# A change to a kernel

A Trainium2 kernel in raw Bass. Each change is traced through the code before it is run; then its result is given, and at the end why.

## The inputs

The reference program's inputs, by name, type and shape:

~~~text
x: float32 [16, 64, 512]
ctx_1024: float32 [16, 1601, 512]
L0_xattn_Wq: float32 [512, 512]
L0_xattn_bq: float32 [512]
L0_xattn_Wkv: float32 [512, 1024]
L0_xattn_bkv: float32 [1024]
L0_xattn_Wout: float32 [512, 512]
L0_xattn_bout: float32 [512]
L0_attn_Wq: float32 [512, 512]
L0_attn_Wk: float32 [512, 512]
L0_attn_Wv: float32 [512, 512]
L0_attn_Wo: float32 [512, 512]
L0_ffn_w1: float32 [8, 2048, 512]
L0_ffn_w2: float32 [8, 512, 1024]
L0_ffn_router_w: float32 [8, 512]
~~~

## The kernel

This version passes the check below. Parts that the changes do not touch are left out, as marked.

~~~python
# ... lines 1 to 4 stand in the diff
F32R = mybir.dt.float32r
U32 = mybir.dt.uint32
I32 = mybir.dt.int32
ALU = mybir.AluOpType
ACT = mybir.ActivationFunctionType
AX = mybir.AxisListType
P = 128
B, LQ, D = 16, 64, 512
# ... lines 13 to 17 left out
NT = B * LQ
TT = NT // P
# ... lines 20 to 26 left out
CHUNK_MAX = CHUNK_W[-1]
TAIL = LC - (JT - 1) * P
E, INTER = 8, 1024
IT = INTER // P
# ... lines 31 to 43 stand in the diff
X_STORES = 16 * (TT + SPARE // P)
ZERO_PIECES = -(-(E * REGION + BLOCK) // (ZERO_ROWS * (B - 1)))
SCRATCH = 4096
WC = 2
# ... lines 48 to 61 left out
LAST_OF_CHUNK = [max(n for n, u in enumerate(UNITS) if u[1] == c) for c in range(CHUNKS)]
# ... lines 63 to 67 left out
START_LAST_OF_CHUNK = [max(n for n, u in enumerate(START) if u[1] == c) for c in range(CHUNKS)]
START_K_WHOLE = [START.index(("K", LAST, p // 2)) for p in range(PAIRS)]
FIRST_SCORES = NU - 3
K_WHOLE = [UNITS.index(("K", CHUNKS - 1, p // 2)) for p in range(PAIRS)]
def pair_of_unit(n):
    return next(p for p in range(PAIRS) if n in sum(AT[p], []))
def positive(value):
    return not isinstance(value, int) or value > 0
def build(nc, x, ctx, wq, bq, wk, wv, bk, bv, wout, bout, lwq, lwk, lwv, lwo, router, w1, w2, out):
    q_parts = nc.dram_tensor("q_parts", (2, D, NT), F32, kind="Internal").ap()
    attn_t = nc.dram_tensor("attn_t", (D, NT), F32, kind="Internal").ap()
    inv_t = nc.dram_tensor("inv_t", (B, PAIRS, 2, LQ), F32, kind="Internal").ap()
    rows_in = nc.dram_tensor("rows_in", ((B - 1) * ZERO_PIECES * ZERO_ROWS, D), F32, kind="Internal").ap()
    slips = nc.dram_tensor("slips", (E * REGION + BLOCK, 2), U32, kind="Internal").ap()
# ... lines 82 to 87 left out
def cross_attention(nc, ident, x, ctx, wq, bq, wk, wv, bk, bv, q_parts, attn_t, inv_t, rows_in):
    with ExitStack() as mem:
        def sb(name, shape, dt=F32):
            return mem.enter_context(nc.sbuf_tensor(name, shape, dt))
# ... lines 92 to 128 left out
        xn_t = v_room[:, 0:DT * NT].rearrange("p (t n) -> p t n", t=DT)
        wk_raw = v_room[:, DT * NT:DT * (NT + D)].rearrange("p (t d) -> p t d", t=DT)
# ... lines 131 to 146 left out
        q_stored = [[sem(f"q_{part}_stored{i}") for i in range(2)] for part in ("hi", "lo")]
# ... lines 148 to 189 left out
        def later(b, par, p, steps):
            if p + steps < PAIRS:
                return b, par, p + steps
            return None if isinstance(b, int) and b == B - 1 else (b + 1, 1 - par, p + steps - PAIRS)
        def splits_at(b, p, kv):
            found = []
            for c in range(CHUNKS):
# ... lines 197 to 199 left out
                if kv and free_at == PAIRS and p == 0 and not (isinstance(b, int) and b == 0):
# ... lines 201 to 203 left out
        def _(sp):
# ... lines 205 to 271 left out
            for n in range(NQ):
# ... lines 273 to 275 left out
                for part, (done, buf) in enumerate(((q_hi_done, q_hi), (q_lo_done, q_lo))):
                    sp.wait_ge(done, n + 1)
                    sp.dma_start(q_parts[part, g * P:(g + 1) * P, half * BANK:(half + 1) * BANK],
                                 buf[n % 2].bitcast(F32)).then_inc(q_stored[part][n % 2], 16)
            for part in range(2):
                for i in range(2):
                    sp.wait_ge(q_stored[part][i], NQ // 2 * 16)
# ... lines 283 to 292 left out
        def _(pool):
            def split_ctx(b, c, ks):
# ... lines 295 to 299 left out
                nc.gpsimd.tensor_tensor(ctx_lo[c % 2][:, 0:w], ctx_raw[c % 2][:, 0:w],
                                        ctx_hi[c % 2][:, 0:w].bitcast(F32), ALU.subtract).then_inc(ctx_lo_done, 1)
# ... lines 302 to 310 left out
            def batch(b, par, kv):
                chunks = CHUNKS * (b + 1) + (2 if isinstance(b, int) and b == 0 else 1)
                for p in range(PAIRS):
# ... lines 314 to 318 left out
                    nc.gpsimd.tensor_tensor(v_parts[:, :, 1, :], v[par][:, :, 64 * p:64 * p + 64],
                                            v_parts[:, :, 0, :].bitcast(F32), ALU.subtract).then_inc(v_lo_done, 1)
# ... lines 321 to 344 left out
        def _(dve):
# ... lines 346 to 364 left out
            def outputs(n, p):
# ... lines 366 to 370 left out
                nc.vector.tensor_tensor(o_mid[:], ps_o[0:64, 0], o_low[:], ALU.add).then_inc(o_step, 1)
                dve.wait_ge(o_step, 2 * n + 2)
                nc.vector.tensor_tensor(o_t[64 * s:64 * s + 64, g, :], ps_o[0:64, 1], o_mid[:], ALU.add).then_inc(o_done, 1)
            def divide(batches):
# ... lines 375 to 378 left out
                nc.vector.tensor_tensor(both, both, rows_inv, ALU.mult).then_inc(o_scaled, 1)
# ... lines 380 to 382 left out
            def guard(n, p):
                q = p % 2
                dve.wait_ge(scores_done, n + 1)
                nc.vector.tensor_reduce(row_max[:, q:q + 1], ps_s[:, S0:S0 + LC], AX.X, ALU.max).then_inc(max_done, 1)
# ... lines 387 to 394 left out
            def rest(n, g, kv):
                m, k, j = rows(TG[g][0]), len(TG[g]), TG[g][0]
                dve.wait_ge(pt_hi_done, n * NG + g + 1)
                nc.vector.tensor_tensor(probs_t[0:m, j:j + k, 1, :], ps_turned[kv][g][0:m, 0:k, :],
                                        probs_t[0:m, j:j + k, 0, :].bitcast(F32), ALU.subtract).then_inc(pt_lo_done, 1)
# ... lines 400 to 428 left out
            def rest_of_values():
                dve.wait_ge(w_hi_done, DT + 1)
                nc.vector.tensor_tensor(wv_lo[:], wv_raw, wv_hi[:].bitcast(F32), ALU.subtract).then_inc(w_lo_done, 1)
            def norm_x():
# ... lines 433 to 438 left out
                nc.vector.tensor_scalar(std[:], mean_var[:, :, 1], LN_EPS, None, ALU.add).then_inc(var_done, 1)
# ... lines 440 to 442 left out
                for t in range(TT):
                    nc.vector.tensor_scalar(xs[:, t, :], xs[:, t, :], mean_var[:, t, 0:1], rstd[:, t:t + 1],
                                            ALU.subtract, ALU.mult).then_inc(xn_done, 1)
            def rest_of_query(n):
# ... lines 447 to 449 left out
                nc.vector.scalar_tensor_tensor(
                    out=q_lo[n % 2], in0=ps_s[:, n % 4 * BANK:(n % 4 + 1) * BANK], scalar=bq_sb[:, n // 2:n // 2 + 1],
                    in1=q_hi[n % 2].bitcast(F32), op0=ALU.add, op1=ALU.subtract).then_inc(q_lo_done, 1)
# ... lines 453 to 455 left out
            nc.vector.tensor_tensor(ctx_lo[0][:, 0:DT * CHUNK_W[0]], ctx_raw[0][:, 0:DT * CHUNK_W[0]],
                                    ctx_hi[0][:, 0:DT * CHUNK_W[0]].bitcast(F32), ALU.subtract).then_inc(ctx_lo_done, 1)
# ... lines 458 to 676 left out
class Tail:
    def __init__(self, nc, mem):
        def sb(name, shape, dt=F32):
            return mem.enter_context(nc.sbuf_tensor(name, shape, dt))
# ... lines 681 to 713 left out
        room("block_room", [(f"kv_blocks{i}", [P, DT, 2, P + DT], F32) for i in range(2)],
             [(f"{n}{i}", [P, BLOCK], F32) for n in ("silu", "y") for i in range(2)])
        room("att_room", [(f"att{i}", [P, D], F32) for i in range(2)] + [(f"att_t{i}", [P, DT, P], F32) for i in range(2)],
             [("down", [P, RB, D], F32)])
# ... lines 718 to 729 left out
def finish_rows(nc, eng, m, r, then, sems):
# ... lines 731 to 733 left out
    nc.vector.tensor_scalar(m.xn[:, r, :], m.x2[:, r, :], m.mean_var[:, r, 0:1], m.rstd[:, r:r + 1],
                            ALU.subtract, ALU.mult).then_inc(xn_done, 1)
def start_rows(nc, eng, m, t, source_ready, then, sems):
# ... lines 737 to 740 left out
    nc.vector.tensor_scalar(m.std[:, t:t + 1], m.mean_var[:, t, 1:2], LN_EPS, None, ALU.add).then_inc(var_done, 1)
SPLIT = ("lwq", "lwk", "lwv")
def output_projection(nc, ident, m, x, attn_t, wout, bout, lwq, lwk, lwv, lwo, router):
    with ExitStack() as stage:
# ... lines 745 to 762 left out
        def _(sp):
            sp.dma_start(wout_sb[:], wout.rearrange("(t p) n -> p t n", p=P)).then_inc(w_loaded["wout"], 16)
            for i in range(4):
                part = slice(i * NT // 4, (i + 1) * NT // 4)
                sp.dma_start(o_t[:, :, part], attn_t.rearrange("(g p) n -> p g n", p=P)[:, :, part]
# ... lines 768 to 793 left out
        def _(pool):
            for i, name in enumerate(SPLIT):
                pool.wait_ge(w_hi_done, i + 1)
                nc.gpsimd.tensor_tensor(m.at[name + "_lo"][:], w_raw[name], m.at[name + "_hi"][:].bitcast(F32),
                                        ALU.subtract).then_inc(w_lo_done, 1)
        @block.vector
        def _(dve):
            steps = [0]
            def then(ins):
                steps[0] += 1
                ins.then_inc(step, 1)
                dve.wait_ge(step, steps[0])
            def add_bias(t):
                dve.wait_ge(x_loaded[t // 2], 16)
                nc.vector.tensor_tensor(xs[:, t, :], xs[:, t, :], m.bout_sb[:], ALU.add).then_inc(x_biased, 1)
            def ready(t):
# ... lines 810 to 813 left out
                nc.vector.tensor_tensor(m.x2[:, t, :], ps[t % 2][:], xs[:, t, :], ALU.add).then_inc(x_added, 1)
# ... lines 815 to 818 left out
            for t in range(TT + 3):
                if t <= TT:
                    norm_rows(nc, dve, m, t, ready, then, norm_sems)
                if t >= 3:
                    r = t - 3
                    dve.wait_ge(xn_hi_done, r + 1)
                    nc.vector.tensor_tensor(xn_lo[:, :, r * P:(r + 1) * P],
                                            ps[2 + r % 2][:].rearrange("p (k c) -> p k c", k=DT),
                                            xn_hi[:, :, r * P:(r + 1) * P].bitcast(F32), ALU.subtract
# ... lines 828 to 849 left out
def attend_route_and_experts(nc, ident, m, rows_in, slips, w1, w2, out):
    with ExitStack() as mem:
        def sb(name, shape, dt=F32):
            return mem.enter_context(nc.sbuf_tensor(name, shape, dt))
# ... lines 854 to 872 left out
        before = sb("before", [P, P], F32R)
        ones = sb("ones", [P, P], F32R)
        region_base = sb("region_base", [P, E])
        limit = sb("limit", [P, E, REGION_BLOCKS])
        slot_no = sb("slot_no", [P, E])
# ... lines 878 to 883 stand in the diff
        last_row = sb("last_row", [P, 1])
        two_pairs = sb("two_pairs", [P, 1])
        pair_from = sb("pair_from", [P, PAIRS_MAX])
# ... lines 887 to 897 left out
        over = sb("over", [P, E, REGION_BLOCKS - 1])
        up_to = sb("up_to", [P, E, E])
        end = sb("end", [P, E])
        past = sb("past", [P, EXTRA, E - 1])
        skip = sb("skip", [P, E - 1])
        slot_f = sb("slot_f", [P, E - 1 + EXTRA])
        row_f = sb("row_f", [P, E - 1 + EXTRA])
        pair_f = sb("pair_f", [P, PAIRS_MAX])
        pairs_f = sb("pairs_f", [P, 1])
        slot_expert = sb("slot_expert", [1, E - 1 + EXTRA], I32)
        slot_row = sb("slot_row", [1, E - 1 + EXTRA], I32)
# ... lines 909 to 911 left out
        counts = sb("counts", [P, E])
# ... lines 913 to 920 left out
        w2_hi, w2_lo, y_hi, y_lo, down = (m.at[n] for n in ("w2_hi", "w2_lo", "y_hi", "y_lo", "down"))
# ... lines 922 to 926 left out
        slot_slips = [sb(f"slot_slips{i}", [P, RB, 2], U32) for i in range(2)]
        ps_pair = [mem.enter_context(nc.psum_tensor(f"ps_pair{i}", [P, 2, BANK], F32)) for i in range(2)]
        ps_one = [mem.enter_context(nc.psum_tensor(f"ps_one{i}", [P, BANK], F32)) for i in range(4)]
        ps_kv, ps_heads = ps_pair
        ps_v, ps_ks, ps_proj, ps_turn = ps_one
        ps_up, ps_d = ps_pair, ps_one[0:RB]
        ps_r = ps_turn[:].rearrange("p (k c) -> p k c", k=DT)
        first_turned = [bank[:].rearrange("p (k c) -> p k c", k=DT) for bank in (ps_v, ps_proj, ps_turn)]
        def turned_rows(s, r):
            return first_turned[r] if isinstance(s, int) and s == 0 else ps_r
# ... lines 937 to 948 left out
        pool_consts, rank_consts = sem("pool_consts"), sem("rank_consts")
# ... lines 950 to 956 left out
        x_stored, added, marked = sem("x_stored"), sem("added"), sem("marked")
# ... lines 958 to 963 left out
        up_done, silu_done, y_done, y_hi_done, y_lo_done = sem("up"), sem("silu"), sem("y"), sem("y_hi"), sem("y_lo")
        parts_done, down_free = sem("down_parts"), sem("down_free")
# ... lines 966 to 973 left out
        def over_slots(engine, slot):
            for k in range(E - 1):
                slot(k, k % 2, False, WIDTH[k])
            engine.wait_ge(tables_done, 5)
            pairs = engine.value_load(slot_pairs[0:1, 0:1], min_val=0, max_val=PAIRS_MAX)
            with engine.Fori(0, PAIRS_MAX) as i:
                with engine.If(i < pairs):
                    slot(i * 2 + E - 1, 1, False, BLOCK)
                    slot(i * 2 + E, 0, False, BLOCK)
            slot(pairs * 2 + E - 1, 1, True, WIDTH[E - 1])
            return pairs * 2 + E - 1
        def is_first(s):
            return isinstance(s, int) and s == 0
        @block.sync
        def _(sp):
            def load_rows(s):
                if positive(s):
                    sp.wait_ge(tables_done, 5)
                    sp.wait_ge(rows_turned, s * RB)
                row = sp.value_load(slot_row[0:1, bass.ds(s, 1)], min_val=0, max_val=E * REGION)
                sp.dma_start(rows[:], rows_in[bass.ds(row, BLOCK), :].rearrange("(r p) d -> p r d", p=P)
                             ).then_inc(rows_loaded, 16)
            def load_slips(s, par):
                if is_first(s):
# ... lines 998 to 1005 stand in the diff
                if is_first(s):
                    sp.wait_ge(tables_done, 1)
                e = sp.value_load(slot_expert[0:1, bass.ds(s, 1)], min_val=0, max_val=E - 1)
                for u in range(IT):
# ... lines 1010 to 1018 left out
                    if positive(n - RAW + 1):
                        sp.wait_ge(w1_lo_done, n - RAW + 1)
                    sp.dma_start(w1_raw[u % RAW][:], w1[bass.ds(e, 1), u].rearrange(
# ... lines 1022 to 1026 left out
            for t in range(TT):
                sp.wait_ge(x_added, t + 1)
                sp.dma_start(out[t * P:(t + 1) * P, :], x2[:, t, :]).then_inc(x_stored, 16)
                if t < SPARE // P:
                    sp.dma_start(out[NT + t * P:NT + (t + 1) * P, :], x2[:, t, :]).then_inc(x_stored, 16)
            load_slips(over_slots(sp, slot), 1)
            sp.wait_ge(x_stored, X_STORES)
# ... lines 1034 to 1051 stand in the diff
                    nc.gpsimd.tensor_tensor(w2_lo[:, WC * c:WC * c + WC, :], w2_raw[c % 2][:],
# ... lines 1053 to 1059 stand in the diff
                                         (limit, [[REGION, E], [BLOCK, REGION_BLOCKS]], 0)):
                nc.gpsimd.iota(table[:], pattern=pattern, base=base, channel_multiplier=0,
# ... lines 1062 to 1068 stand in the diff
                pool.wait_ge(placed, r + 1)
                for j in range(2):
                    nc.gpsimd.indirect_dma_start(
                        out=rows_in, out_offset=bass.IndirectOffsetOnAxis(ap=place[:, r, j:j + 1], axis=0),
                        in_=xn[:, r, :], in_offset=None).then_inc(dispatched, 16)
            pool.wait_ge(combine_ready, 1)
            pool.wait_ge(spare_stored, 16)
            for r in range(TT):
                for j in range(2):
                    nc.gpsimd.indirect_dma_start(
# ... lines 1079 to 1086 stand in the diff
                n = IT * s + u
                act.wait_ge(w1_loaded[u % RAW], 16 * (s * (IT // RAW) + u // RAW + 1))
                if positive(n - RAW + 1):
                    act.wait_ge(up_done, n - RAW + 1)
                nc.scalar.copy(w1_hi[u % RAW][:], w1_raw[u % RAW][:]).then_inc(w1_hi_done, 1)
            def load_w2(s, e, c):
                k = NW2 * s + c
                if positive(k - 1):
                    act.wait_ge(w2_lo_done, k - 1)
                act.dma_start(w2_raw[c % 2][:], w2[bass.ds(e, 1), c].rearrange(
                    "a p (k n) -> (a p) k n", k=WC)).then_inc(w2_loaded[c % 2], 16)
            def split_w2(s, c):
                act.wait_ge(w2_loaded[c % 2], 16 * (s * (NW2 // 2) + c // 2 + 1))
                if positive(s):
                    act.wait_ge(parts_done, IT * (s - 1) + WC * (c + 1))
                nc.scalar.copy(w2_hi[:, WC * c:WC * c + WC, :], w2_raw[c % 2][:]).then_inc(w2_hi_done, 1)
            def round_y(s, u, width):
                act.wait_ge(y_done, IT * s + u + 1)
                if positive(s):
                    act.wait_ge(parts_done, IT * (s - 1) + u + 1)
                nc.scalar.copy(y_hi[:, u, 0:width], y[u % 2][:, 0:width]).then_inc(y_hi_done, 1)
            def round_rows(s, par, r):
                act.wait_ge(rows_turned, s * RB + r + 1)
                nc.scalar.copy(rows_hi[par][:, :, r * P:(r + 1) * P], turned_rows(s, r)).then_inc(rows_hi_done, 1)
            def weigh_down(s, par, tiles):
# ... lines 1112 to 1121 stand in the diff
                    n = IT * s + u
                    if u == 0 and not first:
                        round_y(s - 1, IT - 1, WIDTH[s - 1] if isinstance(s, int) else BLOCK)
                    if u + AHEAD < IT:
# ... lines 1126 to 1132 left out
                    if u > 0:
                        round_y(s, u - 1, width)
                    act.wait_ge(up_done, n + 1)
                    if positive(n - 1):
                        act.wait_ge(y_done, n - 1)
                    nc.scalar.activation(silu[u % 2][:, 0:width], ps_up[u % 2][:, 0, 0:width], ACT.Silu).then_inc(silu_done, 1)
                    if u == 0:
                        if first:
                            act.wait_ge(tables_done, 1)
                        e = act.value_load(slot_expert[0:1, bass.ds(s, 1)], min_val=0, max_val=E - 1)
                        load_w2(s, e, 0)
                    if u % WC == WC - 1 and u // WC + 1 < NW2:
                        load_w2(s, e, u // WC + 1)
# ... lines 1146 to 1152 stand in the diff
                    act.wait_ge(mapped, n - 1)
                nc.scalar.activation(expo[n % 2][:], low[n % 2][:], ACT.Exp).then_inc(expo_done, 1)
            act.wait_ge(zero_done, 5)
            for t in range(STEPS):
# ... lines 1157 to 1181 left out
                split_w1(0, u)
            for r in range(RB):
                round_rows(0, 0, r)
# ... lines 1185 to 1191 stand in the diff
            def then(ins):
                steps[0] += 1
                ins.then_inc(step, 1)
                dve.wait_ge(step, steps[0])
            def split_w1(s, u):
                dve.wait_ge(w1_hi_done, IT * s + u + 1)
                nc.vector.tensor_tensor(w1_lo[u % RAW][:], w1_raw[u % RAW][:], w1_hi[u % RAW][:].bitcast(F32),
                                        ALU.subtract).then_inc(w1_lo_done, 1)
            def rest_y(s, u, width):
                dve.wait_ge(y_hi_done, IT * s + u + 1)
                nc.vector.tensor_tensor(y_lo[:, u, 0:width], y[u % 2][:, 0:width], y_hi[:, u, 0:width].bitcast(F32),
                                        ALU.subtract).then_inc(y_lo_done, 1)
            def rest_rows(s, par, r):
                dve.wait_ge(rows_hi_done, s * RB + r + 1)
                nc.vector.tensor_tensor(rows_lo[par][:, :, r * P:(r + 1) * P], turned_rows(s, r),
                                        rows_hi[par][:, :, r * P:(r + 1) * P].bitcast(F32), ALU.subtract
                                        ).then_inc(rows_lo_done, 1)
            def by_lane(row):
                return row.unsqueeze(1).to_broadcast([P, E, E])
            def by_row(column):
                return column.unsqueeze(2).to_broadcast([P, E, E])
            def slot_tables():
                dve.wait_ge(totalled, 1)
                then(nc.vector.tensor_copy(counts[:], TOTALS))
                then(nc.vector.tensor_tensor(key[:], counts[:], region_base[:], ALU.subtract))
                then(nc.vector.scalar_tensor_tensor(out=key[:], in0=key[:], scalar=float(E), in1=lane[:],
# ... lines 1218 to 1231 stand in the diff
                then(nc.vector.tensor_reduce(end[:], up_to[:], AX.X, ALU.add))
                then(nc.vector.tensor_scalar(pair_f[:], pair_from[:], end[:, E - 1:E], None, ALU.is_lt))
                then(nc.vector.tensor_reduce(pairs_f[:], pair_f[:], AX.X, ALU.add))
                nc.vector.tensor_copy(slot_pairs[:], pairs_f[0:1, :]).then_inc(tables_done, 1)
                then(nc.vector.tensor_scalar(two_pairs[:], pairs_f[:], 2.0, None, ALU.mult))
                some = slot_no[:, 0:EXTRA]
                then(nc.vector.tensor_tensor(past[:], some.unsqueeze(2).to_broadcast([P, EXTRA, E - 1]),
                                             end[:, 0:E - 1].unsqueeze(1).to_broadcast([P, EXTRA, E - 1]), ALU.is_ge))
                then(nc.vector.tensor_reduce(slot_f[:, E - 1:], past[:], AX.X, ALU.add))
                then(nc.vector.tensor_scalar(is_last[:], some, two_pairs[:, 0:1], None, ALU.is_equal))
                last = sorted_f[:, E - 1:E]
                then(nc.vector.tensor_scalar(to_last[:], slot_f[:, E - 1:], -1.0, last, ALU.mult, ALU.add))
                then(nc.vector.tensor_tensor(to_last[:], to_last[:], is_last[:], ALU.mult))
# ... lines 1245 to 1255 stand in the diff
                then(nc.vector.tensor_scalar(last_row[:], last, float(REGION), None, ALU.mult))
                then(nc.vector.tensor_scalar(to_last[:], extra_row, -1.0, last_row[:, 0:1], ALU.mult, ALU.add))
                then(nc.vector.tensor_tensor(to_last[:], to_last[:], is_last[:], ALU.mult))
                then(nc.vector.tensor_tensor(extra_row, extra_row, to_last[:], ALU.add))
                nc.vector.tensor_copy(slot_row[:, E - 1:], row_f[0:1, E - 1:]).then_inc(tables_done, 1)
            def combine_weights():
                dve.wait_ge(exp_done, 1)
                then(nc.vector.tensor_reduce(total[:], lifted[:, :, 0:E], AX.X, ALU.add))
                then(nc.vector.reciprocal(total[:], total[:]))
                nc.vector.tensor_tensor(slip[:, :, :, 1].bitcast(F32), lifted[:, :, E:E + 2],
                                        total[:].unsqueeze(2).to_broadcast([P, TT, 2]), ALU.mult).then_inc(combine_ready, 1)
            def slot(s, par, last, width):
                for u in range(IT):
                    if u == 0 and not is_first(s):
                        rest_y(s - 1, IT - 1, WIDTH[s - 1] if isinstance(s, int) else BLOCK)
# ... lines 1271 to 1274 left out
                    if u > 0:
                        rest_y(s, u - 1, width)
                    dve.wait_ge(silu_done, IT * s + u + 1)
                    nc.vector.tensor_tensor(y[u % 2][:, 0:width], ps_up[u % 2][:, 1, 0:width], silu[u % 2][:, 0:width], ALU.mult
                                            ).then_inc(y_done, 1)
                    if TURN_ROWS < u <= TURN_ROWS + RB and not last:
# ... lines 1281 to 1292 left out
            for n in range(NF + 1):
# ... lines 1294 to 1297 left out
                    nc.vector.tensor_scalar(low[n % 2][:], ps_map[n % 4], 0.0, None, ALU.min).then_inc(low_done, 1)
                if n >= 1:
                    r = n - 1
# ... lines 1301 to 1307 stand in the diff
            then(nc.vector.tensor_scalar(spare_at[:], spare_at[:], SPARE - 1, NT, ALU.bitwise_and, ALU.bitwise_or))
            nc.vector.memset(spare[:, :, 1], 0).then_inc(spare_made, 1)
            nc.vector.tensor_copy(spare[:, :, 0], spare_at[:]).then_inc(spare_made, 1)
            nc.vector.tensor_scalar(taken_before[:, 0, :], lane[:], float(REGION // P), None, ALU.mult).then_inc(counted, 1)
            def ready(t):
                dve.wait_ge(proj_done, t + 1)
                nc.vector.tensor_tensor(x2[:, t, :], ps_proj[:], x2[:, t, :], ALU.add).then_inc(x_added, 1)
                dve.wait_ge(x_added, t + 1)
            def choose(r):
# ... lines 1317 to 1322 left out
                then(nc.vector.tensor_tensor(picked[:, r], lane[:].unsqueeze(1).to_broadcast([P, 2, E]),
                                             top_f[:, r, :].unsqueeze(2).to_broadcast([P, 2, E]), ALU.is_equal))
                nc.vector.tensor_tensor(chosen[:, r, :], picked[:, r, 0], picked[:, r, 1], ALU.add).then_inc(chosen_done, 1)
                dve.wait_ge(chosen_done, r + 1)
                dve.wait_ge(counted, r + 1)
                nc.vector.tensor_tensor(taken_before[:, r + 1, :], taken_before[:, r, :].bitcast(F32),
                                        chosen[:, r, :].bitcast(F32), ALU.add).then_inc(counted, 1)
            def assign(r):
                dve.wait_ge(ranked, r + 1)
                nc.vector.tensor_tensor(at[:, r], RANKS.unsqueeze(1).to_broadcast([P, 2, E]), picked[:, r], ALU.mult
                                        ).then_inc(ranks_read, 1)
                dve.wait_ge(ranks_read, r + 1)
                then(nc.vector.tensor_reduce(place_f[:, r, :], at[:, r], AX.X, ALU.add))
                nc.vector.tensor_copy(place[:, r, :], place_f[:, r, :]).then_inc(placed, 1)
            dve.wait_ge(consts_done, 1)
            for t in range(STEPS):
# ... lines 1339 to 1345 left out
                if 0 <= r < TT:
# ... lines 1347 to 1349 left out
                    for i in range(2):
                        nc.vector.tensor_tensor(
                            kv_blocks[r % 2][:, 2 * i:2 * i + 2, :, 0:P].rearrange("p g b c -> p (g b) c"), kv_of[i],
                            same_head[:].unsqueeze(1).to_broadcast([P, DT, P]), ALU.mult)
                    nc.vector.tensor_tensor(
                        kv_blocks[r % 2][:, :, :, P:].rearrange("p g b c -> p (g b) c"),
                        head_of[:].unsqueeze(1).to_broadcast([P, 2 * DT, DT]),
                        KEY_SUMS.unsqueeze(2).to_broadcast([P, 2 * DT, DT]), ALU.mult).then_inc(blocks_done, 1)
                r = t - HEADS
                if 0 <= r < TT:
                    dve.wait_ge(heads_done, r + 1)
                    then(nc.vector.tensor_scalar(den[r % 2][:], heads[:, :, :, P:], LIN_EPS, None, ALU.add))
# ... lines 1362 to 1364 left out
                    for i in range(2):
                        last = nc.vector.tensor_tensor(
                            att[r % 2][:, i * 2 * P:(i + 1) * 2 * P].rearrange("p (g h c) -> p g h c", g=2, h=DT),
                            heads[:, i, :, 0:P].rearrange("p g (h c) -> p g h c", h=DT),
                            den[r % 2][:, i].unsqueeze(3).to_broadcast([P, 2, DT, HD]), ALU.mult)
# ... lines 1370 to 1377 left out
            for into, source in ((lifted[:, :, 0:E], logits[:]), (lifted[:, :, E:E + 2], top[:, :, 0:2])):
                nc.vector.tensor_tensor(into, source, top[:, :, 0:1].to_broadcast([P, TT, into.shape[2]]), ALU.subtract
# ... lines 1380 to 1384 left out
            for r in range(RB):
                rest_rows(0, 0, r)
            end_slot = over_slots(dve, slot)
            rest_y(end_slot, IT - 1, WIDTH[-1])
        @block.tensor
        def _(pe):
            def product(to, still, moving):
                for k in range(DT):
                    for i, (a, b) in enumerate(((0, 0), (0, 1), (1, 0))):
                        last = nc.tensor.matmul(to, still[a][:, k, :], moving[b][:, k, :],
                                                start=(k == 0 and i == 0), stop=(k == DT - 1 and i == 2))
                return last
            def turn_rows(s, r):
                if r == 0:
                    pe.wait_ge(rows_loaded, 16 * (s + 1))
                if positive(RB * s + r) and not is_first(s):
                    pe.wait_ge(rows_lo_done, RB * s + r)
# ... lines 1402 to 1404 left out
            def up(s, par, u, width):
                n = IT * s + u
                pe.wait_ge(w1_lo_done, n + 1)
                if u == 0:
                    pe.wait_ge(rows_lo_done, RB * (s + 1))
                if positive(n - 1):
                    pe.wait_ge(y_done, n - 1)
                for side in range(2):
                    for k in range(DT):
                        hi, lo = w1_hi[u % RAW][:, k, side, :], w1_lo[u % RAW][:, k, side, :]
                        for i, (still, moving) in enumerate([(hi, rows_hi[par]), (hi, rows_lo[par]), (lo, rows_hi[par])]):
                            last = nc.tensor.matmul(ps_up[u % 2][:, side, 0:width], still, moving[:, k, 0:width],
                                                    start=(k == 0 and i == 0), stop=(k == DT - 1 and i == 2))
                last.then_inc(up_done, 1)
            def down_part(s, k, tiles):
# ... lines 1420 to 1430 stand in the diff
                r = t - ROUTE
                pe.wait_ge(xnt_done, r + 1)
                pe.wait_ge(blocks_done, sums)
# ... lines 1434 to 1439 left out
            def rank(t):
# ... lines 1441 to 1449 left out
            def slot(s, par, last, width):
                for u in range(IT):
                    up(s, par, u, width)
# ... lines 1453 to 1459 stand in the diff
                if n >= 4:
                    pe.wait_ge(mapped, n - 3)
                if n < TT:
                    dims, part = slice(n // 2 * P, (n // 2 + 1) * P), slice(n % 2 * BANK, (n % 2 + 1) * BANK)
                    last = product(ps_map[n % 4], (w_hi["lwq"][:, :, dims], w_lo["lwq"][:, :, dims]),
                                   (xn_hi[:, :, part], xn_lo[:, :, part]))
                else:
                    part = slice((n - TT) * P, (n - TT + 1) * P)
                    last = product(ps_map[n % 4], (xn_hi[:, :, part], xn_lo[:, :, part]), (w_hi["lwk"], w_lo["lwk"]))
                last.then_inc(made, 1)
            for t in range(STEPS):
                if t < TT:
                    if t >= 1:
                        pe.wait_ge(v_copied, 2 * t)
                    part = slice(t * P, (t + 1) * P)
                    product(ps_v[:], (xn_hi[:, :, part], xn_lo[:, :, part]), (w_hi["lwv"], w_lo["lwv"])
# ... lines 1476 to 1511 left out
                if ROUTE <= t < TT:
                    rank(t)
# ... lines 1514 to 1524 left out
                if t > TT:
                    rank(t - 1)
# ... lines 1527 to 1547 left out
            pe.wait_ge(counted, TT + 1)
            pe.wait_ge(ranks_read, TT)
            nc.tensor.matmul(TOTALS, ones[:], taken_before[:, TT, :], start=True, stop=True).then_inc(totalled, 1)
            for r in range(RB):
# ... lines 1552 to 1558 stand in the diff
    import numpy as np
    import concourse.bacc as bacc
    from concourse.bass_utils import run_bass_kernel_spmd
# ... lines 1562 to 1565 left out
    ctx = np.concatenate([ctx[:, :, :, c * CW:c * CW + CHUNK_W[c]].transpose(0, 2, 1, 3).reshape(B + 1, P, -1)
                          for c in range(CHUNKS)], axis=2)
# ... lines 1568 to 1571 left out
    arrays = {
        "x": np.asarray(x).reshape(NT, D),
# ... lines 1574 to 1585 left out
    args.append(nc.dram_tensor(_OUT, (NT + SPARE, D), F32, kind="ExternalOutput").ap())
# ... lines 1587 to 1589 left out
    return r.results[0][_OUT][:NT].reshape(B, LQ, D)
~~~

## The check

Each version is built for the chip and then run in the instruction-level simulator with its race detector on. The run must end, and the outputs must be finite and agree with the reference within bounds. A version can fail by a data race, a semaphore race, a deadlock, NaN or inf, wrong values, a read of memory that it has not written, or a refusal by the build. The simulator fills memory that was never written with NaN and refuses most reads of bytes that still belong to an earlier tile. The race detector takes semaphore waits and drains, with what follows from them, as order. Queue order serves between TensorE's matmuls and transposes, except in the row-tile case below; on another engine it does not order a compute instruction's write after an earlier compute instruction's read, whatever the distance. It also counts as data races, when nothing orders them, two engines on one PSUM bank and 32-partition quadrant, reads included; two matmuls from different row tiles of one tiling mode into one bank and quadrant; and two Pool instructions in which different Q7 cores both read or both write the same 16 partitions, the cores being counted from each operand's start partition. A wait on an engine's compute instruction covers its earlier compute instructions. Most reads of SBUF or PSUM bytes last written under another tensor's name are refused, padding included.

## Change 1, to the kernel above

~~~diff
--- before.py
+++ after.py
@@ -1,4 +1,5 @@
 from contextlib import ExitStack
+from itertools import product as combinations
 import concourse.bass as bass
 from concourse import mybir
 F32 = mybir.dt.float32
@@ -31,13 +32,29 @@
 BANK = 512
 BLOCK = 384
 RB = BLOCK // P
-WIDTH = [min(BLOCK, -(-(2 * NT // (k + 1)) // 2) * 2) for k in range(E)]
-LAST_RB = -(-WIDTH[-1] // P)
-PAIRS_MAX = (2 * NT // (BLOCK + 1) + 1) // 2
-EXTRA = 2 * PAIRS_MAX + 1
+WIDTH = [320, 320, 288, 288, 256, 192, BLOCK, 128]
+RANK_OF_SLOT = [1, 2, 3, 4, 5, 6, 0, 7]
+def most_extra():
+    by_rank = [WIDTH[RANK_OF_SLOT.index(rank)] for rank in range(E)]
+    most = 0
+    for extra in combinations(range(REGION_BLOCKS), repeat=E):
+        least = [by_rank[rank] + BLOCK * (n - 1) + 1 if n else 0 for rank, n in enumerate(extra)]
+        if sum(max(least[rank:]) for rank in range(E)) <= 2 * NT and max(least) <= NT:
+            most = max(most, sum(extra))
+    return most
+def tile_rows(s):
+    width = WIDTH[s] if isinstance(s, int) else BLOCK
+    return [min(P, width - r * P) for r in range(-(-width // P))]
+def tiles_before(s):
+    if isinstance(s, int):
+        return sum(len(tile_rows(k)) for k in range(s))
+    return s * RB - sum(RB - len(tile_rows(k)) for k in range(E - 1))
+LAST_TILES = tile_rows(E - 1)
 ZERO_W = 256
 ZERO_ROWS = P * ZERO_W // D
 REGION_BLOCKS = -(-NT // BLOCK)
+PAIRS_MAX = (most_extra() + 1) // 2
+EXTRA = 2 * PAIRS_MAX + 1
 REGION = REGION_BLOCKS * BLOCK
 SLIPS = (E * REGION + BLOCK) // P
 SPARE = 512
@@ -878,6 +895,10 @@
         rank_of = sb("rank_of", [P, E])
         key = sb("key", [P, E])
         pairwise = sb("pairwise", [P, E, E])
+        lead = sb("lead", [P, E])
+        width_row = sb("width_row", [P, E])
+        width_of = sb("width_of", [P, E])
+        beyond = sb("beyond", [P, E])
         sorted_f = sb("sorted_f", [P, E])
         is_last = sb("is_last", [P, EXTRA])
         to_last = sb("to_last", [P, EXTRA])
@@ -998,8 +1019,8 @@
                     sp.wait_ge(slips_stored, 16 * 2 * TT)
                     sp.wait_ge(tables_done, 5)
                 row = sp.value_load(slot_row[0:1, bass.ds(s, 1)], min_val=0, max_val=E * REGION)
-                if positive(s - 1):
-                    sp.wait_ge(added, 16 * RB * (s - 1))
+                if positive(s):
+                    sp.wait_ge(added, tiles_before(s) * 16)
                 sp.dma_start(slot_slips[par][:], slips[bass.ds(row, BLOCK), :].rearrange("(r p) c -> p r c", p=P)
                              ).then_inc(slips_loaded, 16)
             def slot(s, par, last, width):
@@ -1034,18 +1055,18 @@
         @block.gpsimd
         def _(pool):
             def add_rows(s, par, tiles):
-                pool.wait_ge(down_free, RB * s + tiles)
+                pool.wait_ge(down_free, tiles_before(s) + len(tiles))
                 if is_first(s):
                     pool.wait_ge(x_stored, X_STORES)
                 else:
-                    pool.wait_ge(added, 16 * RB * s)
+                    pool.wait_ge(added, tiles_before(s) * 16)
                 if positive(s):
                     pool.wait_ge(marked, s)
                 nc.gpsimd.tensor_tensor(added_mark[:], ident[:, 0:1], ident[:, 1:2], ALU.subtract).then_inc(marked, 1)
-                for r in range(tiles):
+                for r, m in enumerate(tiles):
                     nc.gpsimd.indirect_dma_start(
-                        out=out, out_offset=bass.IndirectOffsetOnAxis(ap=slot_slips[par][:, r, 0:1], axis=0),
-                        in_=down[:, r, :], in_offset=None, compute_op=ALU.add).then_inc(added, 16)
+                        out=out, out_offset=bass.IndirectOffsetOnAxis(ap=slot_slips[par][0:m, r, 0:1], axis=0),
+                        in_=down[0:m, r, :], in_offset=None, compute_op=ALU.add).then_inc(added, 16)
             def slot(s, par, last, width):
                 for c in range(NW2):
                     pool.wait_ge(w2_hi_done, NW2 * s + c + 1)
@@ -1053,7 +1074,7 @@
                                             w2_hi[:, WC * c:WC * c + WC, :].bitcast(F32), ALU.subtract
                                             ).then_inc(w2_lo_done, 1)
                 if not is_first(s):
-                    add_rows(s - 1, 1 - par, RB)
+                    add_rows(s - 1, 1 - par, tile_rows(s - 1))
             nc.gpsimd.memset(all_ones[:], 1.0).then_inc(pool_consts, 1)
             for table, pattern, base in ((lane, [[1, E]], 0), (slot_no, [[1, E]], 0),
                                          (pair_from, [[2, PAIRS_MAX]], 0), (region_base, [[REGION, E]], 0),
@@ -1062,7 +1083,9 @@
                                allow_small_or_imprecise_dtypes=True).then_inc(pool_consts, 1)
             nc.gpsimd.iota(spare_at[:], pattern=[[1, SLIPS]], base=0, channel_multiplier=SLIPS).then_inc(pool_consts, 1)
             nc.gpsimd.iota(token[:], pattern=[[P, TT], [0, 2]], base=0, channel_multiplier=1).then_inc(pool_consts, 1)
-            pool.wait_ge(pool_consts, 8)
+            for k in range(E):
+                nc.gpsimd.memset(width_row[:, k:k + 1], float(WIDTH[k])).then_inc(pool_consts, 1)
+            pool.wait_ge(pool_consts, 8 + E)
             nc.gpsimd.affine_select(out=triangle[:], in_=all_ones[:], compare_op=ALU.is_gt, fill=0.0, base=0,
                                     pattern=[[1, P]], channel_multiplier=-1).then_inc(pool_consts, 1)
             for r in range(TT):
@@ -1079,8 +1102,8 @@
                         out=slips, out_offset=bass.IndirectOffsetOnAxis(ap=place[:, r, j:j + 1], axis=0),
                         in_=slip[:, r, j, :], in_offset=None).then_inc(slips_stored, 16)
             last = over_slots(pool, slot)
-            add_rows(last, 1, LAST_RB)
-            pool.wait_ge(added, 16 * (RB * last + LAST_RB))
+            add_rows(last, 1, LAST_TILES)
+            pool.wait_ge(added, (tiles_before(last) + len(LAST_TILES)) * 16)
         @block.scalar
         def _(act):
             def split_w1(s, u):
@@ -1112,10 +1135,10 @@
                 act.wait_ge(parts_done, IT * (s + 1))
                 act.wait_ge(slips_loaded, 16 * (s + 1))
                 if positive(s):
-                    act.wait_ge(added, 16 * RB * s)
-                for r in range(tiles):
-                    nc.scalar.activation(down[:, r, :], ps_d[r][:], ACT.Copy, scale=slot_slips[par][:, r, 1:2].bitcast(F32)
-                                         ).then_inc(down_free, 1)
+                    act.wait_ge(added, tiles_before(s) * 16)
+                for r, m in enumerate(tiles):
+                    nc.scalar.activation(down[0:m, r, :], ps_d[r][0:m, :], ACT.Copy,
+                                         scale=slot_slips[par][0:m, r, 1:2].bitcast(F32)).then_inc(down_free, 1)
             def slot(s, par, last, width):
                 first = is_first(s)
                 for u in range(IT):
@@ -1146,7 +1169,7 @@
                     if TURN_ROWS < u <= TURN_ROWS + RB and not last:
                         round_rows(s + 1, 1 - par, u - TURN_ROWS - 1)
                 if not first:
-                    weigh_down(s - 1, 1 - par, RB)
+                    weigh_down(s - 1, 1 - par, tile_rows(s - 1))
             for n in range(NF):
                 act.wait_ge(low_done, n + 1)
                 if n >= 2:
@@ -1185,7 +1208,7 @@
             end_slot = over_slots(act, slot)
             round_y(end_slot, IT - 1, WIDTH[-1])
             split_w2(end_slot, NW2 - 1)
-            weigh_down(end_slot, 1, LAST_RB)
+            weigh_down(end_slot, 1, LAST_TILES)
         @block.vector
         def _(dve):
             steps = [0]
@@ -1218,14 +1241,23 @@
                                                     op0=ALU.mult, op1=ALU.subtract))
                 then(nc.vector.tensor_tensor(pairwise[:], by_lane(key[:]), by_row(key[:]), ALU.is_gt))
                 then(nc.vector.tensor_reduce(rank_of[:], pairwise[:], AX.X, ALU.add))
+                then(nc.vector.tensor_scalar(lead[:], rank_of[:], 0.0, float(E - 1), ALU.is_equal, ALU.mult))
+                then(nc.vector.scalar_tensor_tensor(out=lead[:], in0=rank_of[:], scalar=-1.0, in1=lead[:],
+                                                    op0=ALU.add, op1=ALU.add))
+                then(nc.vector.tensor_scalar(beyond[:], rank_of[:], float(E - 1), None, ALU.is_equal))
+                then(nc.vector.tensor_tensor(rank_of[:], lead[:], beyond[:], ALU.add))
                 then(nc.vector.tensor_tensor(pairwise[:], by_lane(rank_of[:]), by_row(slot_no[:]), ALU.is_equal))
                 then(nc.vector.tensor_tensor(pairwise[:], pairwise[:], by_lane(lane[:]), ALU.mult))
                 then(nc.vector.tensor_reduce(sorted_f[:], pairwise[:], AX.X, ALU.add))
                 nc.vector.tensor_copy(slot_expert[:, 0:E - 1], sorted_f[0:1, 0:E - 1]).then_inc(tables_done, 1)
                 then(nc.vector.tensor_scalar(row_f[:, 0:E - 1], sorted_f[:, 0:E - 1], float(REGION), None, ALU.mult))
                 nc.vector.tensor_copy(slot_row[:, 0:E - 1], row_f[0:1, 0:E - 1]).then_inc(tables_done, 1)
-                then(nc.vector.tensor_tensor(over[:], counts[:].unsqueeze(2).to_broadcast([P, E, REGION_BLOCKS - 1]),
-                                             limit[:, :, 1:], ALU.is_gt))
+                then(nc.vector.tensor_tensor(pairwise[:], by_row(rank_of[:]), by_lane(slot_no[:]), ALU.is_equal))
+                then(nc.vector.tensor_tensor(pairwise[:], pairwise[:], by_lane(width_row[:]), ALU.mult))
+                then(nc.vector.tensor_reduce(width_of[:], pairwise[:], AX.X, ALU.add))
+                then(nc.vector.tensor_tensor(beyond[:], counts[:], width_of[:], ALU.subtract))
+                then(nc.vector.tensor_tensor(over[:], beyond[:].unsqueeze(2).to_broadcast([P, E, REGION_BLOCKS - 1]),
+                                             limit[:, :, 0:REGION_BLOCKS - 1], ALU.is_gt))
                 then(nc.vector.tensor_reduce(blocks[:], over[:], AX.X, ALU.add))
                 then(nc.vector.tensor_tensor(up_to[:], by_row(lane[:]), by_lane(lane[:]), ALU.is_ge))
                 then(nc.vector.tensor_tensor(up_to[:], up_to[:], by_lane(blocks[:]), ALU.mult))
@@ -1245,11 +1277,13 @@
                 then(nc.vector.tensor_tensor(slot_f[:, E - 1:], slot_f[:, E - 1:], to_last[:], ALU.add))
                 nc.vector.tensor_copy(slot_expert[:, E - 1:], slot_f[0:1, E - 1:]).then_inc(tables_done, 1)
                 then(nc.vector.tensor_scalar(skip[:], blocks[:, 0:E - 1], -float(BLOCK), float(REGION), ALU.mult, ALU.add))
+                then(nc.vector.tensor_tensor(skip[:], skip[:], width_of[:, 1:E], ALU.add))
+                then(nc.vector.tensor_tensor(skip[:], skip[:], width_of[:, 0:E - 1], ALU.subtract))
                 then(nc.vector.tensor_tensor(past[:], past[:], skip[:].unsqueeze(1).to_broadcast([P, EXTRA, E - 1]),
                                              ALU.mult))
                 extra_row = row_f[:, E - 1:]
                 then(nc.vector.tensor_reduce(extra_row, past[:], AX.X, ALU.add))
-                then(nc.vector.tensor_scalar(extra_row, extra_row, float(BLOCK), None, ALU.add))
+                then(nc.vector.tensor_scalar(extra_row, extra_row, width_of[:, 0:1], None, ALU.add))
                 then(nc.vector.scalar_tensor_tensor(out=extra_row, in0=some, scalar=float(BLOCK), in1=extra_row,
                                                     op0=ALU.mult, op1=ALU.add))
                 then(nc.vector.tensor_scalar(extra_row, extra_row, float(E * REGION), None, ALU.min))
@@ -1301,7 +1335,7 @@
                     dve.wait_ge(expo_done, r + 1)
                     nc.vector.scalar_tensor_tensor(out=mapped_to(r), in0=ps_map[r % 4], scalar=0.0,
                                                    in1=expo[r % 2][:], op0=ALU.max, op1=ALU.add).then_inc(mapped, 1)
-            dve.wait_ge(pool_consts, 9)
+            dve.wait_ge(pool_consts, 9 + E)
             nc.vector.tensor_copy(before[:], triangle[:]).then_inc(rank_consts, 1)
             nc.vector.tensor_copy(ones[:], all_ones[:]).then_inc(rank_consts, 1)
             nc.vector.tensor_copy(slip[:, :, :, 0], token[:])
@@ -1420,11 +1454,11 @@
                 pe.wait_ge(y_lo_done, IT * s + k + 1)
                 pe.wait_ge(w2_lo_done, NW2 * s + k // WC + 1)
                 if k == 0 and positive(s):
-                    pe.wait_ge(down_free, RB * s)
-                for r in range(tiles):
-                    yh, yl = (part[:, k, r * P:(r + 1) * P] for part in (y_hi, y_lo))
+                    pe.wait_ge(down_free, tiles_before(s))
+                for r, m in enumerate(tiles):
+                    yh, yl = (part[:, k, r * P:r * P + m] for part in (y_hi, y_lo))
                     for i, (still, moving) in enumerate([(yh, w2_hi), (yh, w2_lo), (yl, w2_hi)]):
-                        last = nc.tensor.matmul(ps_d[r][:], still, moving[:, k, :], start=(k == 0 and i == 0),
+                        last = nc.tensor.matmul(ps_d[r][0:m, :], still, moving[:, k, :], start=(k == 0 and i == 0),
                                                 stop=(k == IT - 1 and i == 2))
                 last.then_inc(parts_done, 1)
             def route(t, sums):
@@ -1453,7 +1487,7 @@
                     if not is_first(s):
                         if u == 0 and isinstance(s, int) and s == 1:
                             pe.wait_ge(tables_done, 1)
-                        down_part(s - 1, u, RB)
+                        down_part(s - 1, u, tile_rows(s - 1))
                     if TURN_ROWS <= u < TURN_ROWS + RB and not last:
                         turn_rows(s + 1, u - TURN_ROWS)
             for n in range(NF):
@@ -1552,7 +1586,7 @@
                 turn_rows(0, r)
             end_slot = over_slots(pe, slot)
             for k in range(IT):
-                down_part(end_slot, k, LAST_RB)
+                down_part(end_slot, k, LAST_TILES)
 _OUT = "out_dram"
 def kernel(x, ctx_1024, L0_xattn_Wq, L0_xattn_bq, L0_xattn_Wkv, L0_xattn_bkv, L0_xattn_Wout, L0_xattn_bout,
            L0_attn_Wq, L0_attn_Wk, L0_attn_Wv, L0_attn_Wo, L0_ffn_w1, L0_ffn_w2, L0_ffn_router_w):
~~~

### Trace

1. Hunks in order.
 - Import: `product` as `combinations`.
 - Constants: hand-set `WIDTH`, `RANK_OF_SLOT`, `most_extra`, `tile_rows`, `tiles_before`, `LAST_TILES`; `PAIRS_MAX` and `EXTRA` moved after `REGION_BLOCKS`.
 - SBUF: `lead`, `width_row`, `width_of`, `beyond`, [P, 8] each.
 - SP `load_slips`: another threshold on `added`.
 - Pool `add_rows` and its caller: counts and partition ranges of the indirect adds.
 - Pool constants: eight memsets; `pool_consts` wait 8 becomes 8 + E.
 - Pool end: final `added` wait.
 - ACT `weigh_down` and two callers: `ps_d`, `down`, `down_free`.
 - DVE `slot_tables`: slot order, widths, extra block counts and rows.
 - DVE: `pool_consts` wait 9 + E.
 - PE `down_part` and two callers: tile heights.

2. Constants. NT = 1024 and REGION_BLOCKS = ceil(1024/384) = 3, both defined before `most_extra` is called; `LAST_TILES` uses only `WIDTH`, `P` and `E`. Widths by rank are 384, 320, 320, 288, 288, 256, 192, 128. One extra for every rank needs 385+321+321+289+289+257+193+129 = 2184 > 2048. Without rank 7 it needs 2055, and without rank 0 it needs 2120, since the suffix maximum 321 stands in. Without ranks 0 and 7 fits at six. A double on rank 0 costs 769, then 321+321+289+289 gives 1989, again six. So PAIRS_MAX = 7//2 = 3 and EXTRA = 7. The old formula gave (2048//385 + 1)//2 = 3 too, so the shapes are unchanged and `slot_no[:, 0:7]` fits.

3. Do two extra blocks always suffice? `over` has REGION_BLOCKS − 1 = 2 columns. Rank 0 reaches 384+768 = 1152 and rank 1 reaches 1088, against at most 1024 tokens. Rank 2 can hold at most 682, and lower ranks fewer. Coverage is complete.

4. Tile counts. `tile_rows` gives [128,128,64] twice, [128,128,32] twice, [128,128], [128,64], [128]*3, [128]. Lengths for slots 0 to 6 are 3,3,3,3,2,2,3, a deficit of 2. Static `tiles_before(7)` is 19 and the dynamic form gives 21−2 = 19. The first dynamic slot calls `add_rows(s - 1)` with a dynamic 6: 18−2 = 16, and the static sum of six slots is 16. A dynamic 5 would give 13 against 14, but no printed call forms `tiles_before` of it. Slot 6 has width BLOCK, matching `WIDTH[s-1] if isinstance(s, int) else BLOCK` in `round_y` and `rest_y`.

5. Slot order. `lead` is 7 for rank 0 and otherwise 0; then `rank − 1 + lead` gives 6 for rank 0, 0 to 5 for ranks 1 to 6, and 6 for rank 7. `beyond` adds 1 to rank 7, giving 7. This equals the inverse of `RANK_OF_SLOT`. The middle rank 4 goes to slot 3, width 288, as step 2 assumes. Each dependent op goes through `then`, which waits on `step`.

6. Widths and blocks. The second `pairwise` has [expert][slot] equality, times `width_row` along slots; the reduction gives `width_of` by expert. `counts` still holds the region base, since the subtraction of it writes `key`, and `limit` holds e*REGION + i*BLOCK. So `counts − width_of > limit[:, :, 0:2]` tests count > width + i*BLOCK. That is the right count of extra blocks.

7. Extra rows. The sum over earlier experts of REGION − BLOCK*blocks + width[e+1] − width[e], plus `width_of[:, 0:1]`, plus slot*BLOCK, telescopes to e*REGION + width[e] + BLOCK*(slot − earlier blocks). The pointer scalar is one fp32 [P, 1] column. A padding slot lands past expert 7's rows at no more than 8*REGION, and `slips` has BLOCK rows beyond that. The last slot gets `last_row` as before. `tables_done` still counts 1 to 5 in order.

8. `width_row`: who writes it? Eight Pool memsets, one column each, all from partition 0, so every core owns the same partitions in each. The earlier incs are one memset, five iotas, `spare_at` and `token`, 8 in all. The wait of 16 is met before `affine_select` issues; DVE waits 17, which covers all. Growth is 128 bytes a partition, plainly small.

9. Could partial tiles read unwritten bytes? For width 320, `y_hi[:, u, 0:320]` and `y_lo` are written; `down_part` reads 0:128, 128:256, 256:320. For 288 the last is 256:288, and for the last slot 0:128. PE writes `ps_d[r][0:m]`, ACT reads the same m partitions into `down[0:m]`, and the DMA reads `down[0:m]` with `slot_slips[par][0:m]`. The Trainium skill's PSUM page says one `first_mm` clears the bank over the quadrants written, and all three products of every k use the same m, so accumulation holds. All m start at partition 0 and K stays 128, so no row tile changes. The loop variable `m` hides the outer `m` only in functions that use captured names in the lines printed.

10. Reuse of `ps_d` and `down`. Slot 1 `down_part` waits `down_free` 3, slot 5 waits 14, slot 7 waits 19: all ACT reads before. ACT waits `added` 16*`tiles_before(s)` before rewriting `down`, and Pool waits the same before the next slot's accumulates. The Trainium skill's DMA page makes the full increment the sign that data has landed; these thresholds equal everything issued so far. The final wait covers all slots plus one tile.

11. `load_slips(s)` waited for adds through slot s−2; now it waits through s−1. For buffer reuse this is stronger, so no race. Can it close a cycle? The printed tail loads the final slips after `over_slots`, implying that slot s loads those of s−1, now needing adds of s−2. These follow `weigh_down(s-2)` at the end of ACT slot s−1, and on Pool the w2 remainders of slot s−1. ACT may need some w1 units of slot s first, because of `AHEAD`. Only a `load_slips` placed before those w1 loads would hang; the placing lines and `AHEAD` are left out, so no cycle can be shown. For the final call, all w1 loads have already been issued and `weigh_down(last-1)` needs only slips of last−1, so that one closes.

12. Weighing: tables, counts, tile heights and thresholds agree at static slots, the first dynamic slot and the last. The riskiest new access is the `slot_slips` load with its tighter wait on SP: race-safe by `sp.wait_ge(added, tiles_before(s) * 16)`, with a residual chance of a hang from its unseen position. A pass is forecast.

Verdict before the run: it passes the check (chance of passing: 77 in 100).

### Result

The version passed the check. It also gave the right result on a Trainium2 chip.

## Why change 1 passed

A near version failed with a semaphore race:

~~~text
SemaphoreRace: SP (I-16465) waits for semaphore $225 t_added >= 208, which can be met by Pool (I-9059) (incremented it to 208) and also by Pool (I-9062) (incremented it to 224): on hardware the wait may pass after either.
~~~

From that version to this one:

~~~diff
--- before.py
+++ after.py
@@ -1020,6 +1020,6 @@
                     sp.wait_ge(tables_done, 5)
                 row = sp.value_load(slot_row[0:1, bass.ds(s, 1)], min_val=0, max_val=E * REGION)
-                if positive(s - 1):
-                    sp.wait_ge(added, tiles_before(s - 1) * 16)
+                if positive(s):
+                    sp.wait_ge(added, tiles_before(s) * 16)
                 sp.dma_start(slot_slips[par][:], slips[bass.ds(row, BLOCK), :].rearrange("(r p) c -> p r c", p=P)
                              ).then_inc(slips_loaded, 16)
~~~

The riskiest place is the wait in `load_slips`, because the printed `tiles_before` has two forms. For integers it gives 0, 3, 6, 9, 12, 14, 16, 19. For a runtime `s` it gives `s * RB` less the full deficit of 2, which is right at 6 (16) and 7 (19) but gives 13 at 5, where the count is 14.

The near version waited on `tiles_before(s - 1) * 16`. A runtime `s` of 6 makes that 13 * 16 = 208, the number in the message. Slot 4 has two tiles, whose adds raise `added` to 208 and 224, and `add_rows` waits for nothing between them. So 208 falls inside a pair of DMAs in flight on one semaphore. That the call was `load_slips` with runtime 6 is likely; its line is left out.

`sp.wait_ge(added, tiles_before(s) * 16)` asks 16 * 16 = 256 there, the end of slot 5. Nothing can pass it early: slot 6's adds wait for `down_free`, and `weigh_down` first waits for the slips that this load brings.

The rule behind the message: a wait races when an increment that it does not count, but that could stand in for one that it counts, is ordered neither after the wait nor after the increments that it counts. The Trainium skill's DMA page agrees that increments of DMAs in flight together fill one count.

The trace in hindsight. The forecast was right. Step 4 decided it: "A dynamic 5 would give 13 against 14, but no printed call forms `tiles_before` of it". That 13 is the near version's 208. Step 11 saw the moved wait as a stronger guard for buffer reuse and did not join it to step 4, so the line's purpose was only half found. Step 11 rested on left-out lines for the place of the `load_slips` call and for `AHEAD`; the pass in the simulator and the right result on a chip settle its doubt about a hang for the inputs run.

To carry over. Where a semaphore threshold comes from a formula with one form for static slots and one for runtime slots of unequal tile counts, evaluate the runtime form at every offset a call uses, and check that each value is the end of a slot's increments.
